# A change to a kernel

A Trainium2 kernel in Tile for eight cores. Each change is traced through the code before it is run; then its result is given, and at the end why.

## The inputs

From the reference program:

~~~python
kernel_name = 'mk_adj_preln_d1_adj_r2_1c4a02'
_drawn_inputs = setup_float32
def setup_float32(seed: int=0):
    np.random.seed(seed)
    _w = jnp.asarray
    def _rec_inputs():
        import jax
        import jax.numpy as jnp
        _gk = jax.random.key(0)
        x = 7.22e-05 + 1 * jax.random.normal(jax.random.fold_in(_gk, 1), (16, 512, 512), jnp.float32)
        _a = jax.random.bernoulli(jax.random.fold_in(_gk, 2), 0.03125, (16, 512, 512))
        _a = jnp.logical_or(_a, jnp.swapaxes(_a, -1, -2))
        _a = jnp.logical_or(_a, jnp.eye(512, dtype=bool))
        _af = _a.astype(jnp.float32)
        _af = _af * jax.random.uniform(jax.random.fold_in(_gk, 3), (16, 512, 512), jnp.float32, 0.05, 4.42607)
        adj = _af
        return (x, adj)
    x, adj = _rec_inputs()
    def _L0_gnn_setup():
        import jax, jax.numpy as jnp
        import numpy as np
        NUM_HEADS = 16
        key = jax.random.key(0)
        ks = jax.random.split(key, 7)
        B, N, D = (16, 256, 512)
        return {'x': jax.random.normal(ks[0], (B, N, D), dtype=jnp.float32), 'spatial_encoding': jax.random.normal(ks[1], (B, N, N), dtype=jnp.float32), 'edge_encoding': jax.random.normal(ks[2], (B, N, N), dtype=jnp.float32), 'Wq': jax.random.normal(ks[3], (D, D), dtype=jnp.float32) * D ** (-0.5), 'Wk': jax.random.normal(ks[4], (D, D), dtype=jnp.float32) * D ** (-0.5), 'Wv': jax.random.normal(ks[5], (D, D), dtype=jnp.float32) * D ** (-0.5), 'Wo': jax.random.normal(ks[6], (D, D), dtype=jnp.float32) * D ** (-0.5)}
    _L0_gnn_all = _L0_gnn_setup()
    _L0_gnn_in = {k: v for k, v in _L0_gnn_all.items() if k in ('Wq', 'Wk', 'Wv', 'Wo')}
    del _L0_gnn_all
    return {'x': x, 'adj': adj, 'L0_gnn_Wq': _L0_gnn_in['Wq'], 'L0_gnn_Wk': _L0_gnn_in['Wk'], 'L0_gnn_Wv': _L0_gnn_in['Wv'], 'L0_gnn_Wo': _L0_gnn_in['Wo']}
def setup_float32(seed=0):
    import zlib
    import numpy as np
    out = dict(_drawn_inputs(seed))
    spreads = {}
    factors = {'L0_gnn_Wq': 3.249, 'L0_gnn_Wk': 3.203}
    for name, (base, spread) in spreads.items():
        noise = np.random.default_rng([zlib.crc32(name.encode()), seed]).standard_normal(out[name].shape)
        drawn = base * np.exp(spread * noise) if base else spread * noise
        out[name] = jnp.asarray(drawn.astype(out[name].dtype))
    for name, factor in factors.items():
        out[name] = (out[name] * factor).astype(out[name].dtype)
    return out
def setup_inputs():
    return {k: jnp.asarray(v).astype(jnp.bfloat16) for k, v in setup_float32(0).items()}
~~~

## The kernel

This version passes the check below.

~~~python
import concourse.bass as bass
import concourse.mybir as mybir
import concourse.tile as tile
from concourse.libnrt import (
    PhysicalAddress,
    get_dma_mask_from_physical,
    logical_to_physical_core_id,
)
BF = mybir.dt.bfloat16
F32 = mybir.dt.float32
AF = mybir.ActivationFunctionType
ALU = mybir.AluOpType
ENG = mybir.EngineType
NB = 2
N = 512
D = 512
T = 4
G = 4
HPG = 4
HD = 32
SCALE = float(D) ** -0.5
EPS = 1e-5
def input_shard_spec():
    ax = ("core_a", "core_b", "hbm")
    return {"x": (ax, None, None), "adj": (ax, None, None)}
def kernel(tc, ins, outs):
    nc = tc.nc
    out = outs[0]
    x, adj = ins["x"], ins["adj"]
    wins = {k: ins["L0_gnn_W" + k] for k in "qkvo"}
    with (
        tc.sbuf_pool(name="const", bufs=1) as cp,
        tc.sbuf_pool(name="work", bufs=2) as wp,
        tc.psum_pool(name="ps", bufs=3) as ps,
    ):
        ident = cp.tile([128, 128], BF, name="ident")
        nc.gpsimd.memset(ident[:], 1.0)
        nc.gpsimd.affine_select(
            out=ident[:], in_=ident[:], compare_op=ALU.is_equal, fill=0.0,
            base=0, pattern=[[-1, 128]], channel_multiplier=1,
        )
        epsn = cp.tile([128, 1], F32, name="epsn")
        nc.gpsimd.memset(epsn[:], -0.5)
        chunks = [(0, 0, 4), (1, 0, 2), (1, 2, 2)]
        recv = [cp.tile([128, 7, L * D], BF, name=f"recv{i}") for i, (_, _, L) in enumerate(chunks)]
        xs = [cp.tile([128, T, D], BF, name=f"xs{b}") for b in range(NB)]
        an = [cp.tile([128, T, N], BF, name=f"an{b}") for b in range(NB)]
        wn = {k: cp.tile([128, 4, D], BF, name=f"wn_{k}", tag="wn", bufs=3) for k in "qkvo"}
        wt = {k: cp.tile([128, 4, D], BF, name=f"wt_{k}") for k in "qkvo"}
        def load_x(b, eng):
            for h in range(2):
                eng.dma_start(
                    out=xs[b][:, 2 * h:2 * h + 2, :],
                    in_=x[b].rearrange("(p t) d -> p t d", t=T)[:, 2 * h:2 * h + 2, :],
                )
        def load_w(k, eng):
            for h in range(2):
                eng.dma_start(
                    out=wn[k][:, 2 * h:2 * h + 2, :],
                    in_=wins[k].rearrange("(c p) d -> p c d", p=128)[:, 2 * h:2 * h + 2, :],
                )
        def load_adj(b, eng):
            eng.dma_start(out=an[b][:], in_=adj[b].rearrange("(p t) m -> p t m", t=T))
        load_x(0, nc.sync)
        load_w("q", nc.scalar)
        load_w("k", nc.sync)
        load_adj(0, nc.sync)
        load_w("v", nc.scalar)
        load_x(1, nc.sync)
        load_adj(1, nc.sync)
        load_w("o", nc.sync)
        va = [cp.tile([128, T, 16, HD + 1], BF, name=f"va{b}") for b in range(NB)]
        for b in range(NB):
            nc.gpsimd.memset(va[b][:, :, :, HD:HD + 1], 1.0)
        hT = [cp.tile([128, 4, N], BF, name=f"hT{b}", tag="hy", bufs=3) for b in range(NB)]
        ET = [cp.tile([128, T, N], BF, name=f"ET{b}") for b in range(NB)]
        qT = [[cp.tile([128, N], BF, name=f"qT{b}{g}") for g in range(G)] for b in range(NB)]
        kT = [[cp.tile([128, N], BF, name=f"kT{b}{g}") for g in range(G)] for b in range(NB)]
        osb = [cp.tile([128, T, D], BF, name=f"osb{b}") for b in range(NB)]
        oT = [[cp.tile([128, N], BF, name=f"oT{b}{g}") for g in range(G)] for b in range(NB)]
        ysb = [cp.tile([128, T, D], BF, name=f"y{b}", tag="hy", bufs=3) for b in range(NB)]
        def m_tile(dt=F32):
            return ps.tile([128, 2048 // mybir.dt.size(dt)], dt, name="m", tag="m", bufs=2)
        def transpose4(dst, srcs):
            pt = m_tile(BF)
            for i, s in enumerate(srcs):
                nc.tensor.transpose(pt[:, i * 128:(i + 1) * 128], s, ident[:])
            return pt[:, :512].rearrange("p (a b) -> p a b", a=4)
        def w_t(k, eb, on_act=False):
            pt = transpose4(None, [wn[k][:, eb, dk * 128:(dk + 1) * 128] for dk in range(4)])
            if on_act:
                nc.scalar.copy(wt[k][:, :, eb * 128:(eb + 1) * 128], pt)
            else:
                nc.vector.tensor_copy(wt[k][:, :, eb * 128:(eb + 1) * 128], pt)
        def layernorm(b):
            xh = wp.tile([128, T, D], BF, name="xh", tag="xh", bufs=1)
            st = wp.tile([128, T, 6], F32, name="st")
            mv = wp.tile([128, T, 2], F32, name="mv")
            rs = wp.tile([128, T], F32, name="rs")
            ve = wp.tile([128, T], F32, name="ve")
            nb = wp.tile([128, T], F32, name="nb")
            for t in range(T):
                nc.vector.bn_stats(st[:, t, :], xs[b][:, t, :])
            for t in range(T):
                nc.vector.bn_aggr(mv[:, t, :], st[:, t, :])
            nc.vector.tensor_scalar(ve[:], mv[:, :, 1], EPS, None, ALU.add)
            nc.gpsimd.tensor_tensor(rs[:], ve[:], epsn[:].to_broadcast([128, T]), ALU.pow)
            nc.vector.scalar_tensor_tensor(
                out=nb[:], in0=mv[:, :, 0], scalar=-1.0, in1=rs[:], op0=ALU.mult, op1=ALU.mult
            )
            for t in range(T):
                nc.gpsimd.tensor_scalar(
                    xh[:, t, :], xs[b][:, t, :], rs[:, t:t + 1], nb[:, t:t + 1], ALU.mult, ALU.add
                )
            for t in range(T):
                pt = transpose4(None, [xh[:, t, dk * 128:(dk + 1) * 128] for dk in range(4)])
                nc.vector.tensor_scalar(hT[b][:, :, t * 128:(t + 1) * 128], pt, 0.0, None, ALU.max)
        def adj_t(b, t):
            cols = an[b][:].rearrange("p t (q u) -> p t u q", u=T)
            pt = transpose4(None, [cols[:, tt, t, :] for tt in range(T)])
            nc.scalar.activation(
                ET[b][:, t, :].rearrange("p (a c) -> p a c", a=4), pt, AF.Exp, scale=2.0
            )
        def qk(b, g):
            for k, dst in (("q", qT), ("k", kT)):
                pm = m_tile()
                for dk in range(4):
                    nc.tensor.matmul(
                        pm[:], lhsT=wt[k][:, dk, g * 128:(g + 1) * 128], rhs=hT[b][:, dk, :],
                        start=dk == 0, stop=dk == 3,
                    )
                if k == "q":
                    nc.vector.tensor_scalar(dst[b][g][:], pm[:], SCALE, None, ALU.mult)
                else:
                    nc.vector.tensor_copy(dst[b][g][:], pm[:])
        def v_proj(b, t):
            pm = m_tile()
            for dk in range(4):
                nc.tensor.matmul(
                    pm[:], lhsT=hT[b][:, dk, t * 128:(t + 1) * 128], rhs=wt["v"][:, dk, :],
                    start=dk == 0, stop=dk == 3,
                )
            nc.vector.tensor_copy(
                va[b][:, t, :, :HD], pm[:].rearrange("p (h d) -> p h d", d=HD)
            )
        def scores(b, g, t0, L):
            W = 128 * L
            per = 512 // W
            P = [wp.tile([128, T, 2, W], BF, name="P", tag="P", bufs=4) for _ in range(2)]
            for u in range(T // per):
                for pair in range(2):
                    S = ps.tile([128, 2, 512], F32, name="S", tag="S", bufs=3)
                    with tc.high_priority():
                        for j in range(2):
                            h4 = pair * 2 + j
                            r = slice(h4 * HD, (h4 + 1) * HD)
                            for i in range(per):
                                mt = u * per + i
                                nc.tensor.matmul(
                                    S[:, j, i * W:(i + 1) * W],
                                    lhsT=kT[b][g][r, mt * 128:(mt + 1) * 128],
                                    rhs=qT[b][g][r, t0 * 128:t0 * 128 + W],
                                    start=True, stop=True, tile_position=(h4 * HD, 0),
                                )
                        pe = wp.tile([128, 2, per, W], BF, name="pe", tag="pe", bufs=4)
                        nc.scalar.activation(
                            pe[:], S[:].rearrange("p j (i w) -> p j i w", w=W), AF.Exp
                        )
                    for j in range(2):
                        nc.vector.tensor_tensor(
                            P[pair][:, u * per:(u + 1) * per, j, :],
                            pe[:, j, :, :],
                            ET[b][:, u * per:(u + 1) * per, t0 * 128:t0 * 128 + W],
                            ALU.mult,
                        )
            return P
        def pv(b, g, t0, L, P):
            for pair in range(2):
                om = m_tile()
                ov = om[:, :L * 2 * (HD + 1)].rearrange("p (l j c) -> p l j c", l=L, j=2)
                for l in range(L):
                    for j in range(2):
                        h = g * HPG + pair * 2 + j
                        for mt in range(T):
                            nc.tensor.matmul(
                                ov[:, l, j, :],
                                lhsT=P[pair][:, mt, j, l * 128:(l + 1) * 128],
                                rhs=va[b][:, mt, h, :],
                                start=mt == 0, stop=mt == T - 1,
                            )
                rec = wp.tile([128, L, 2, 1], F32, name="rec", tag="rec", bufs=4)
                nc.vector.reciprocal(rec[:], ov[:, :, :, HD:HD + 1])
                h0 = (g * HPG + pair * 2) * HD
                nc.vector.tensor_tensor(
                    osb[b][:, t0:t0 + L, h0:h0 + 2 * HD].rearrange("p l (j c) -> p l j c", j=2),
                    ov[:, :, :, :HD], rec[:].to_broadcast([128, L, 2, HD]), ALU.mult,
                )
            pt = m_tile(BF)
            for l in range(L):
                nc.tensor.transpose(
                    pt[:, l * 128:(l + 1) * 128],
                    osb[b][:, t0 + l, g * 128:(g + 1) * 128], ident[:],
                )
            nc.vector.tensor_copy(oT[b][g][:, t0 * 128:(t0 + L) * 128], pt[:, :L * 128])
        def out_proj(b, t):
            pm = m_tile()
            for g in range(G):
                nc.tensor.matmul(
                    pm[:], lhsT=oT[b][g][:, t * 128:(t + 1) * 128], rhs=wt["o"][:, g, :],
                    start=g == 0, stop=g == G - 1,
                )
            nc.vector.tensor_tensor(ysb[b][:, t, :], pm[:], xs[b][:, t, :], ALU.add)
        with tc.collective(
            replica_groups=[list(range(8))], shared_outs=[r[:] for r in recv], sems=len(chunks)
        ) as cc:
            def exchange(ci):
                b, t0, L = chunks[ci]
                mine = ysb[b][:, t0:t0 + L, :].rearrange("p t d -> p (t d)")
                for arm in tc.SwitchCoreId([ENG.Pool, ENG.SP], n=128):
                    lead = arm.logical - arm.logical % 8
                    root = logical_to_physical_core_id(lead, arm.node_id_4)
                    if arm.logical == lead:
                        total = 0
                        for r in range(1, 8):
                            other = logical_to_physical_core_id(lead + r, arm.node_id_4)
                            total += bin(get_dma_mask_from_physical(other, root)).count("1")
                        rows = out.rearrange("(r b) (p t) d -> r b p t d", b=NB, t=T)
                        nc.sync.dma_start(
                            out=rows[0, b, :, t0:t0 + L, :], in_=ysb[b][:, t0:t0 + L, :]
                        )
                        if ci == 0:
                            cc.wait_entry_barrier(synchronizes=[])
                        cc.wait_inc(cc.sems[ci], total, acquire=[recv[ci][:]])
                        for r in range(1, 8):
                            nc.sync.dma_start(
                                out=rows[r, b, :, t0:t0 + L, :],
                                in_=recv[ci][:, r - 1, :].rearrange("p (t d) -> p t d", t=L),
                            )
                    else:
                        pa = PhysicalAddress.from_phys(root, node_id=arm.node_id_4)
                        cc.remote_dma(
                            recv[ci][:, arm.logical - lead - 1, :], mine,
                            remote_sem=cc.sems[ci], pid=pa.pnc, routing_id=pa.rid,
                            dma_engine_mask=get_dma_mask_from_physical(int(arm) % 128, root),
                        )
            w_t("q", 0, True)
            w_t("k", 0, True)
            layernorm(0)
            qk(0, 0)
            for t in range(T):
                adj_t(0, t)
            for eb in range(4):
                w_t("v", eb, True)
            steps = [(0, g, 0, 4) for g in range(G)]
            for t0, L in ((0, 2), (2, 2)):
                steps += [(1, g, t0, L) for g in range(G)]
            pend = None
            for si, (b, g, t0, L) in enumerate(steps):
                P = scores(b, g, t0, L)
                if si == 0:
                    for t in range(T):
                        v_proj(0, t)
                if si < 3:
                    w_t("q", si + 1)
                    w_t("k", si + 1)
                    qk(0, si + 1)
                if si == 1:
                    layernorm(1)
                    for t in range(T):
                        adj_t(1, t)
                if si == 2:
                    for eb in range(4):
                        w_t("o", eb)
                if si == 3:
                    qk(1, 0)
                    for t in range(T):
                        v_proj(1, t)
                if 4 <= si < 7:
                    qk(1, si - 3)
                if pend is not None:
                    pv(*pend[1], pend[0])
                    pb, pg, pt0, pL = pend[1]
                    if pg == G - 1:
                        for t in range(pt0, pt0 + pL):
                            out_proj(pb, t)
                        exchange(chunks.index((pb, pt0, pL)))
                pend = (P, (b, g, t0, L))
            pv(*pend[1], pend[0])
            pb, pg, pt0, pL = pend[1]
            for t in range(pt0, pt0 + pL):
                out_proj(pb, t)
            exchange(len(chunks) - 1)
~~~

## The check

Each version is built for the chip and then run in the instruction-level simulator with its race detector on. The run must end, and the outputs must be finite and agree with the reference within bounds. A version can fail by a data race, a semaphore race, a deadlock, NaN or inf, wrong values, a read of memory that it has not written, or a refusal by the build. The simulator fills memory that was never written with NaN and refuses most reads of bytes that still belong to an earlier tile. Tile gives a tile its slot at its first write; tiles of one tag take their slots in the order in which the code first writes them, while other ready work may be reordered; a deadlock over slots is found when the kernel is built.

## Change 1, to the kernel above

~~~diff
--- before.py
+++ after.py
@@ -39,36 +39,37 @@
             out=ident[:], in_=ident[:], compare_op=ALU.is_equal, fill=0.0,
             base=0, pattern=[[-1, 128]], channel_multiplier=1,
         )
-        epsn = cp.tile([128, 1], F32, name="epsn")
-        nc.gpsimd.memset(epsn[:], -0.5)
+        epst = cp.tile([128, 1], F32, name="epst")
+        nc.gpsimd.memset(epst[:], EPS)
         chunks = [(0, 0, 4), (1, 0, 2), (1, 2, 2)]
         recv = [cp.tile([128, 7, L * D], BF, name=f"recv{i}") for i, (_, _, L) in enumerate(chunks)]
         xs = [cp.tile([128, T, D], BF, name=f"xs{b}") for b in range(NB)]
         an = [cp.tile([128, T, N], BF, name=f"an{b}") for b in range(NB)]
         wn = {k: cp.tile([128, 4, D], BF, name=f"wn_{k}", tag="wn", bufs=3) for k in "qkvo"}
         wt = {k: cp.tile([128, 4, D], BF, name=f"wt_{k}") for k in "qkvo"}
-        def load_x(b, eng):
-            for h in range(2):
-                eng.dma_start(
-                    out=xs[b][:, 2 * h:2 * h + 2, :],
-                    in_=x[b].rearrange("(p t) d -> p t d", t=T)[:, 2 * h:2 * h + 2, :],
-                )
-        def load_w(k, eng):
-            for h in range(2):
-                eng.dma_start(
-                    out=wn[k][:, 2 * h:2 * h + 2, :],
-                    in_=wins[k].rearrange("(c p) d -> p c d", p=128)[:, 2 * h:2 * h + 2, :],
-                )
+        def load_x(b, ts, eng):
+            eng.dma_start(
+                out=xs[b][:, ts, :], in_=x[b].rearrange("(p t) d -> p t d", t=T)[:, ts, :]
+            )
+        def load_w(k, cs, eng):
+            eng.dma_start(
+                out=wn[k][:, cs, :], in_=wins[k].rearrange("(c p) d -> p c d", p=128)[:, cs, :]
+            )
         def load_adj(b, eng):
             eng.dma_start(out=an[b][:], in_=adj[b].rearrange("(p t) m -> p t m", t=T))
-        load_x(0, nc.sync)
-        load_w("q", nc.scalar)
-        load_w("k", nc.sync)
+        load_x(0, slice(0, 1), nc.sync)
+        load_x(0, slice(1, 2), nc.scalar)
+        load_x(0, slice(2, 3), nc.sync)
+        load_x(0, slice(3, 4), nc.scalar)
+        load_w("q", slice(0, 1), nc.sync)
+        load_w("k", slice(0, 1), nc.scalar)
         load_adj(0, nc.sync)
-        load_w("v", nc.scalar)
-        load_x(1, nc.sync)
+        load_w("q", slice(1, 4), nc.sync)
+        load_w("k", slice(1, 4), nc.sync)
+        load_w("v", slice(0, 4), nc.sync)
+        load_x(1, slice(0, 4), nc.sync)
         load_adj(1, nc.sync)
-        load_w("o", nc.sync)
+        load_w("o", slice(0, 4), nc.sync)
         va = [cp.tile([128, T, 16, HD + 1], BF, name=f"va{b}") for b in range(NB)]
         for b in range(NB):
             nc.gpsimd.memset(va[b][:, :, :, HD:HD + 1], 1.0)
@@ -81,58 +82,63 @@
         ysb = [cp.tile([128, T, D], BF, name=f"y{b}", tag="hy", bufs=3) for b in range(NB)]
         def m_tile(dt=F32):
             return ps.tile([128, 2048 // mybir.dt.size(dt)], dt, name="m", tag="m", bufs=2)
-        def transpose4(dst, srcs):
+        def transpose_n(srcs):
             pt = m_tile(BF)
             for i, s in enumerate(srcs):
                 nc.tensor.transpose(pt[:, i * 128:(i + 1) * 128], s, ident[:])
-            return pt[:, :512].rearrange("p (a b) -> p a b", a=4)
-        def w_t(k, eb, on_act=False):
-            pt = transpose4(None, [wn[k][:, eb, dk * 128:(dk + 1) * 128] for dk in range(4)])
-            if on_act:
-                nc.scalar.copy(wt[k][:, :, eb * 128:(eb + 1) * 128], pt)
-            else:
-                nc.vector.tensor_copy(wt[k][:, :, eb * 128:(eb + 1) * 128], pt)
+            n = len(srcs)
+            return pt[:, :n * 128].rearrange("p (a b) -> p a b", a=n)
+        def evac(dst, src, on_act):
+            with tc.high_priority():
+                if on_act:
+                    nc.scalar.copy(dst, src)
+                else:
+                    nc.vector.tensor_copy(dst, src)
+        def w_t(k, eb, on_act=True):
+            pt = transpose_n([wn[k][:, eb, dk * 128:(dk + 1) * 128] for dk in range(4)])
+            evac(wt[k][:, :, eb * 128:(eb + 1) * 128], pt, on_act)
+        xh = [None, None]
         def layernorm(b):
-            xh = wp.tile([128, T, D], BF, name="xh", tag="xh", bufs=1)
+            xh[b] = wp.tile([128, T, D], BF, name="xh", tag="xh", bufs=1)
             st = wp.tile([128, T, 6], F32, name="st")
             mv = wp.tile([128, T, 2], F32, name="mv")
+            ln = wp.tile([128, T], F32, name="ln")
             rs = wp.tile([128, T], F32, name="rs")
-            ve = wp.tile([128, T], F32, name="ve")
-            nb = wp.tile([128, T], F32, name="nb")
             for t in range(T):
                 nc.vector.bn_stats(st[:, t, :], xs[b][:, t, :])
             for t in range(T):
                 nc.vector.bn_aggr(mv[:, t, :], st[:, t, :])
-            nc.vector.tensor_scalar(ve[:], mv[:, :, 1], EPS, None, ALU.add)
-            nc.gpsimd.tensor_tensor(rs[:], ve[:], epsn[:].to_broadcast([128, T]), ALU.pow)
-            nc.vector.scalar_tensor_tensor(
-                out=nb[:], in0=mv[:, :, 0], scalar=-1.0, in1=rs[:], op0=ALU.mult, op1=ALU.mult
-            )
+            nc.scalar.activation(ln[:], mv[:, :, 1], AF.Ln, bias=epst[:])
+            nc.scalar.activation(rs[:], ln[:], AF.Exp, scale=-0.5)
             for t in range(T):
-                nc.gpsimd.tensor_scalar(
-                    xh[:, t, :], xs[b][:, t, :], rs[:, t:t + 1], nb[:, t:t + 1], ALU.mult, ALU.add
-                )
-            for t in range(T):
-                pt = transpose4(None, [xh[:, t, dk * 128:(dk + 1) * 128] for dk in range(4)])
+                nc.vector.tensor_scalar(
+                    xh[b][:, t, :], xs[b][:, t, :], mv[:, t, 0:1], rs[:, t:t + 1],
+                    ALU.subtract, ALU.mult,
+                )
+        def h_t(b, t):
+            pt = transpose_n([xh[b][:, t, dk * 128:(dk + 1) * 128] for dk in range(4)])
+            with tc.high_priority():
                 nc.vector.tensor_scalar(hT[b][:, :, t * 128:(t + 1) * 128], pt, 0.0, None, ALU.max)
         def adj_t(b, t):
             cols = an[b][:].rearrange("p t (q u) -> p t u q", u=T)
-            pt = transpose4(None, [cols[:, tt, t, :] for tt in range(T)])
-            nc.scalar.activation(
-                ET[b][:, t, :].rearrange("p (a c) -> p a c", a=4), pt, AF.Exp, scale=2.0
-            )
-        def qk(b, g):
-            for k, dst in (("q", qT), ("k", kT)):
-                pm = m_tile()
-                for dk in range(4):
-                    nc.tensor.matmul(
-                        pm[:], lhsT=wt[k][:, dk, g * 128:(g + 1) * 128], rhs=hT[b][:, dk, :],
-                        start=dk == 0, stop=dk == 3,
-                    )
+            pt = transpose_n([cols[:, tt, t, :] for tt in range(T)])
+            with tc.high_priority():
+                nc.scalar.activation(
+                    ET[b][:, t, :].rearrange("p (a c) -> p a c", a=4), pt, AF.Exp, scale=2.0
+                )
+        def qk(k, b, g):
+            dst = (qT if k == "q" else kT)[b][g]
+            pm = m_tile()
+            for dk in range(4):
+                nc.tensor.matmul(
+                    pm[:], lhsT=wt[k][:, dk, g * 128:(g + 1) * 128], rhs=hT[b][:, dk, :],
+                    start=dk == 0, stop=dk == 3,
+                )
+            with tc.high_priority():
                 if k == "q":
-                    nc.vector.tensor_scalar(dst[b][g][:], pm[:], SCALE, None, ALU.mult)
+                    nc.vector.tensor_scalar(dst[:], pm[:], SCALE, None, ALU.mult)
                 else:
-                    nc.vector.tensor_copy(dst[b][g][:], pm[:])
+                    nc.vector.tensor_copy(dst[:], pm[:])
         def v_proj(b, t):
             pm = m_tile()
             for dk in range(4):
@@ -140,68 +146,62 @@
                     pm[:], lhsT=hT[b][:, dk, t * 128:(t + 1) * 128], rhs=wt["v"][:, dk, :],
                     start=dk == 0, stop=dk == 3,
                 )
-            nc.vector.tensor_copy(
-                va[b][:, t, :, :HD], pm[:].rearrange("p (h d) -> p h d", d=HD)
-            )
-        def scores(b, g, t0, L):
+            evac(va[b][:, t, :, :HD], pm[:].rearrange("p (h d) -> p h d", d=HD), True)
+        Ps = {}
+        def visit(b, g, t0, L, u):
             W = 128 * L
             per = 512 // W
-            P = [wp.tile([128, T, 2, W], BF, name="P", tag="P", bufs=4) for _ in range(2)]
-            for u in range(T // per):
+            P = wp.tile([128, HPG, per, W], BF, name="P", tag="P", bufs=10)
+            Ps[b, g, t0, u] = P
+            S = [ps.tile([128, 2, 512], F32, name="S", tag="S", bufs=3) for _ in range(2)]
+            with tc.high_priority():
+                for i in range(per):
+                    mt = u * per + i
+                    for h4 in range(HPG):
+                        r = slice(h4 * HD, (h4 + 1) * HD)
+                        nc.tensor.matmul(
+                            S[h4 // 2][:, h4 % 2, i * W:(i + 1) * W],
+                            lhsT=kT[b][g][r, mt * 128:(mt + 1) * 128],
+                            rhs=qT[b][g][r, t0 * 128:t0 * 128 + W],
+                            start=True, stop=True, tile_position=(h4 * HD, 0),
+                        )
                 for pair in range(2):
-                    S = ps.tile([128, 2, 512], F32, name="S", tag="S", bufs=3)
-                    with tc.high_priority():
-                        for j in range(2):
-                            h4 = pair * 2 + j
-                            r = slice(h4 * HD, (h4 + 1) * HD)
-                            for i in range(per):
-                                mt = u * per + i
-                                nc.tensor.matmul(
-                                    S[:, j, i * W:(i + 1) * W],
-                                    lhsT=kT[b][g][r, mt * 128:(mt + 1) * 128],
-                                    rhs=qT[b][g][r, t0 * 128:t0 * 128 + W],
-                                    start=True, stop=True, tile_position=(h4 * HD, 0),
-                                )
-                        pe = wp.tile([128, 2, per, W], BF, name="pe", tag="pe", bufs=4)
-                        nc.scalar.activation(
-                            pe[:], S[:].rearrange("p j (i w) -> p j i w", w=W), AF.Exp
+                    nc.scalar.activation(
+                        P[:, 2 * pair:2 * pair + 2, :, :],
+                        S[pair][:].rearrange("p j (i w) -> p j i w", w=W), AF.Exp,
+                    )
+            e = ET[b][:, u * per:(u + 1) * per, t0 * 128:t0 * 128 + W]
+            nc.vector.tensor_tensor(
+                P[:], P[:], e.unsqueeze(1).to_broadcast([128, HPG, per, W]), ALU.mult
+            )
+        def pv(b, g, t0, L, pair):
+            per = 4 // L
+            om = m_tile()
+            ov = om[:, :L * 2 * (HD + 1)].rearrange("p (l j c) -> p l j c", l=L, j=2)
+            for l in range(L):
+                for j in range(2):
+                    h4 = pair * 2 + j
+                    for mt in range(T):
+                        nc.tensor.matmul(
+                            ov[:, l, j, :],
+                            lhsT=Ps[b, g, t0, mt // per][:, h4, mt % per, l * 128:(l + 1) * 128],
+                            rhs=va[b][:, mt, g * HPG + h4, :],
+                            start=mt == 0, stop=mt == T - 1,
                         )
-                    for j in range(2):
-                        nc.vector.tensor_tensor(
-                            P[pair][:, u * per:(u + 1) * per, j, :],
-                            pe[:, j, :, :],
-                            ET[b][:, u * per:(u + 1) * per, t0 * 128:t0 * 128 + W],
-                            ALU.mult,
-                        )
-            return P
-        def pv(b, g, t0, L, P):
-            for pair in range(2):
-                om = m_tile()
-                ov = om[:, :L * 2 * (HD + 1)].rearrange("p (l j c) -> p l j c", l=L, j=2)
-                for l in range(L):
-                    for j in range(2):
-                        h = g * HPG + pair * 2 + j
-                        for mt in range(T):
-                            nc.tensor.matmul(
-                                ov[:, l, j, :],
-                                lhsT=P[pair][:, mt, j, l * 128:(l + 1) * 128],
-                                rhs=va[b][:, mt, h, :],
-                                start=mt == 0, stop=mt == T - 1,
-                            )
-                rec = wp.tile([128, L, 2, 1], F32, name="rec", tag="rec", bufs=4)
+            rec = wp.tile([128, L, 2, 1], F32, name="rec", tag="rec", bufs=4)
+            h0 = (g * HPG + pair * 2) * HD
+            with tc.high_priority():
                 nc.vector.reciprocal(rec[:], ov[:, :, :, HD:HD + 1])
-                h0 = (g * HPG + pair * 2) * HD
                 nc.vector.tensor_tensor(
                     osb[b][:, t0:t0 + L, h0:h0 + 2 * HD].rearrange("p l (j c) -> p l j c", j=2),
                     ov[:, :, :, :HD], rec[:].to_broadcast([128, L, 2, HD]), ALU.mult,
                 )
-            pt = m_tile(BF)
-            for l in range(L):
-                nc.tensor.transpose(
-                    pt[:, l * 128:(l + 1) * 128],
-                    osb[b][:, t0 + l, g * 128:(g + 1) * 128], ident[:],
-                )
-            nc.vector.tensor_copy(oT[b][g][:, t0 * 128:(t0 + L) * 128], pt[:, :L * 128])
+        def o_t(b, g, t0, L):
+            pt = transpose_n([osb[b][:, t0 + l, g * 128:(g + 1) * 128] for l in range(L)])
+            with tc.high_priority():
+                nc.vector.tensor_copy(
+                    oT[b][g][:, t0 * 128:(t0 + L) * 128].rearrange("p (a c) -> p a c", a=L), pt
+                )
         def out_proj(b, t):
             pm = m_tile()
             for g in range(G):
@@ -209,7 +209,8 @@
                     pm[:], lhsT=oT[b][g][:, t * 128:(t + 1) * 128], rhs=wt["o"][:, g, :],
                     start=g == 0, stop=g == G - 1,
                 )
-            nc.vector.tensor_tensor(ysb[b][:, t, :], pm[:], xs[b][:, t, :], ALU.add)
+            with tc.high_priority():
+                nc.vector.tensor_tensor(ysb[b][:, t, :], pm[:], xs[b][:, t, :], ALU.add)
         with tc.collective(
             replica_groups=[list(range(8))], shared_outs=[r[:] for r in recv], sems=len(chunks)
         ) as cc:
@@ -243,50 +244,61 @@
                             remote_sem=cc.sems[ci], pid=pa.pnc, routing_id=pa.rid,
                             dma_engine_mask=get_dma_mask_from_physical(int(arm) % 128, root),
                         )
-            w_t("q", 0, True)
-            w_t("k", 0, True)
-            layernorm(0)
-            qk(0, 0)
-            for t in range(T):
-                adj_t(0, t)
-            for eb in range(4):
-                w_t("v", eb, True)
-            steps = [(0, g, 0, 4) for g in range(G)]
-            for t0, L in ((0, 2), (2, 2)):
-                steps += [(1, g, t0, L) for g in range(G)]
-            pend = None
-            for si, (b, g, t0, L) in enumerate(steps):
-                P = scores(b, g, t0, L)
-                if si == 0:
-                    for t in range(T):
-                        v_proj(0, t)
-                if si < 3:
-                    w_t("q", si + 1)
-                    w_t("k", si + 1)
-                    qk(0, si + 1)
-                if si == 1:
-                    layernorm(1)
-                    for t in range(T):
-                        adj_t(1, t)
-                if si == 2:
-                    for eb in range(4):
-                        w_t("o", eb)
-                if si == 3:
-                    qk(1, 0)
-                    for t in range(T):
-                        v_proj(1, t)
-                if 4 <= si < 7:
-                    qk(1, si - 3)
-                if pend is not None:
-                    pv(*pend[1], pend[0])
-                    pb, pg, pt0, pL = pend[1]
-                    if pg == G - 1:
-                        for t in range(pt0, pt0 + pL):
-                            out_proj(pb, t)
-                        exchange(chunks.index((pb, pt0, pL)))
-                pend = (P, (b, g, t0, L))
-            pv(*pend[1], pend[0])
-            pb, pg, pt0, pL = pend[1]
-            for t in range(pt0, pt0 + pL):
-                out_proj(pb, t)
-            exchange(len(chunks) - 1)
+            fill = {
+                0: [("at", 0, 0), ("at", 0, 1), ("wt", "q", 1), ("wt", "k", 1)],
+                1: [("at", 0, 2), ("at", 0, 3), ("q", 0, 1)],
+                2: [("k", 0, 1), ("wt", "v", 0), ("wt", "v", 1)],
+                3: [("wt", "v", 2), ("wt", "v", 3), ("v", 0, 0)],
+                4: [("v", 0, 1), ("wt", "q", 2), ("wt", "k", 2)],
+                5: [("v", 0, 2), ("v", 0, 3)],
+                6: [("pv", 0, 0, 0, 4, 0), ("q", 0, 2)],
+                7: [("pv", 0, 0, 0, 4, 1), ("k", 0, 2), ("ot", 0, 0, 0, 4)],
+                8: [("wt", "q", 3), ("wt", "k", 3), ("ln", 1)],
+                9: [("pv", 0, 1, 0, 4, 0), ("q", 0, 3)],
+                10: [("pv", 0, 1, 0, 4, 1), ("k", 0, 3), ("ot", 0, 1, 0, 4)],
+                11: [("ht", 1, 0), ("ht", 1, 1), ("at", 1, 0), ("at", 1, 1)],
+                12: [("ht", 1, 2), ("ht", 1, 3), ("at", 1, 2), ("at", 1, 3)],
+                13: [("pv", 0, 2, 0, 4, 0), ("pv", 0, 2, 0, 4, 1)],
+                14: [("q", 1, 0), ("wt", "o", 0), ("wt", "o", 1), ("ot", 0, 2, 0, 4)],
+                15: [("k", 1, 0), ("wt", "o", 2), ("wt", "o", 3)],
+                16: [("q", 1, 1), ("v", 1, 0)],
+                17: [("k", 1, 1), ("pv", 0, 3, 0, 4, 0)],
+                18: [("q", 1, 2), ("pv", 0, 3, 0, 4, 1)],
+                19: [("k", 1, 2), ("ot", 0, 3, 0, 4), ("v", 1, 1)],
+                20: [("q", 1, 3), ("v", 1, 2)],
+                21: [("k", 1, 3), ("v", 1, 3)],
+                22: [("op", 0, 0), ("pv", 1, 0, 0, 2, 0), ("pv", 1, 0, 0, 2, 1)],
+                23: [("op", 0, 1), ("op", 0, 2), ("ot", 1, 0, 0, 2)],
+                24: [("op", 0, 3), ("ex", 0), ("pv", 1, 1, 0, 2, 0), ("pv", 1, 1, 0, 2, 1)],
+                25: [("pv", 1, 2, 0, 2, 0), ("pv", 1, 2, 0, 2, 1), ("ot", 1, 1, 0, 2)],
+                26: [("pv", 1, 3, 0, 2, 0), ("pv", 1, 3, 0, 2, 1), ("ot", 1, 2, 0, 2)],
+                27: [("ot", 1, 3, 0, 2), ("op", 1, 0)],
+                28: [("op", 1, 1), ("ex", 1), ("pv", 1, 0, 2, 2, 0), ("pv", 1, 0, 2, 2, 1)],
+                29: [("ot", 1, 0, 2, 2)],
+                30: [("pv", 1, 1, 2, 2, 0), ("pv", 1, 1, 2, 2, 1)],
+                31: [("ot", 1, 1, 2, 2), ("pv", 1, 2, 2, 2, 0), ("pv", 1, 2, 2, 2, 1),
+                     ("ot", 1, 2, 2, 2), ("pv", 1, 3, 2, 2, 0), ("pv", 1, 3, 2, 2, 1),
+                     ("ot", 1, 3, 2, 2), ("op", 1, 2), ("op", 1, 3), ("ex", 2)],
+            }
+            ops = {
+                "wt": w_t, "at": adj_t, "ht": h_t, "v": v_proj, "pv": pv, "ot": o_t,
+                "op": out_proj, "ex": exchange, "ln": layernorm,
+                "q": lambda b, g: qk("q", b, g), "k": lambda b, g: qk("k", b, g),
+            }
+            visits = [(0, g, 0, 4, u) for g in range(G) for u in range(4)]
+            visits += [(1, g, t0, 2, u) for t0 in (0, 2) for g in range(G) for u in range(2)]
+            with tc.manual_schedule(engines={ENG.PE}):
+                warm = m_tile()
+                for _ in range(40):
+                    nc.tensor.matmul(warm[:, :128], lhsT=ident[:], rhs=ident[:], start=True, stop=True)
+                w_t("q", 0)
+                w_t("k", 0)
+                layernorm(0)
+                for t in range(T):
+                    h_t(0, t)
+                qk("q", 0, 0)
+                qk("k", 0, 0)
+                for i, v in enumerate(visits):
+                    visit(*v)
+                    for f in fill[i]:
+                        ops[f[0]](*f[1:])
~~~

### Trace

**Step 1. The hunks, in order.**
- `epsn` (-0.5) becomes `epst`, memset to `EPS`.
- `load_x` and `load_w` take slices. The loads are recut over `nc.sync` and `nc.scalar`, over tiles `xs` and `wn` (tag "wn", 3 slots).
- `transpose4` becomes `transpose_n`, and `evac` raises the priority. Both use tag "m" (2 PSUM slots).
- `layernorm` computes `rs` with Ln and Exp on ScalarE, and `xh` in one VectorE op per `t`. `h_t` is split out.
- `adj_t` is unchanged in what it writes, `ET[b][:, t, :]`. `qk` is split by `k`.
- `scores` becomes `visit`: one `P` per (b, g, t0, u), tag "P" with 10 slots, two `S` per visit (tag "S", 3 slots), and `pe` removed.
- `pv` is split by pair, and `o_t` is split out.
- The driver becomes a prologue, 32 `visits` and a `fill` table, inside `tc.manual_schedule(engines={ENG.PE})`.

**Step 2. Loads.** The four `xs[0]` slices 0:1, 1:2, 2:3 and 3:4 cover T=4. `wn["q"]` and `wn["k"]` are covered by 0:1 and 1:4. `wn["o"]` is the fourth tile over three slots, so it needs q, k or v released. The last `w_t("v", 3)` is in `fill[3]`, and the last q and k reads are in `fill[8]`. The first read of `wn["o"]` is in `fill[14]`. Its DMA is the last input load on `nc.sync`, so it holds up no other load. This closes.

**Step 3. Layernorm operands.** `nc.scalar.activation(ln[:], mv[:, :, 1], AF.Ln, bias=epst[:])` gives ln(var+eps). `scale=-0.5` in the Exp then gives (var+eps)^-0.5. `epst` is [128,1] F32 and is written by a memset. The `tensor_scalar` takes `mv[:, t, 0:1]` and `rs[:, t:t + 1]`, both F32; the Trainium skill's page on DVE scalar operands requires two pointer scalars to share a dtype, and they do. The value is (x-mean)*rs, the same as before. `xh` has one slot: `layernorm(1)` in `fill[8]` follows all four `h_t(0, t)` of the prologue. This closes.

**Step 4. PSUM.** An `S` tile is 2*512*4 = 4096 bytes, two banks. Three take 6 banks and "m" takes 2, so 8 in all. Do row tiles share a bank? For h4 = 0, 1, 2, 3 the target is `S[0]` bank 0, `S[0]` bank 1, `S[1]` bank 0, `S[1]` bank 1. The four differ, and at per=2 the second `i` returns to the same row tile's own bank. The Trainium skill's PSUM page warns only of different row tiles in one bank × quadrant, so the new matmul order is sound there. The `warm` tile holds an "m" slot, is written 40 times and is never read, so nothing is spoiled.

**Step 5. P slots.** One `P` is 4*512*2 = 4096 bytes, so ten take 40 KiB. The former `P` (4 × 8 KiB) and `pe` (4 × 2 KiB) also took 40 KiB. Does visit i find the slot of visit i-10 free?
- Visit 10 needs P0, whose readers are in fills 6 and 7.
- Visit 14 needs P4, read in fills 9 and 10.
- Visit 18 needs P8, read in fill 13.
- Visit 22 needs P12, read in fills 17 and 18.
- Visit 26 needs P16, read in fill 22.
- Visit 28 needs P18, read in fill 24.
- Visit 30 needs P20, read in fill 25.

Each last reader lies earlier in PE order than the visit that needs the slot, so there is no cycle here.

**Step 6. Producers before consumers for q, k and v.** `qT[0][0]` and `kT[0][0]` come from the prologue.
- For g=1: `wt` in fill 0, q in fill 1, k in fill 2, used at visit 4.
- For g=2: fills 4, 6 and 7, used at visit 8.
- For g=3: fills 8, 9 and 10, used at visit 12.
- For b=1, g=0: `ht` in fills 11 and 12, q in 14, k in 15, used at visit 16. The later ones run 16/17, 18/19 and 20/21 before visits 18, 20 and 22.
- `va[0]` is complete in fill 5, before `pv` in fill 6. `va[1]` is complete in fill 21, before `pv` in fill 22.

These close.

**Step 7. Producers before consumers for ET.** Each visit ends with a read:
`e = ET[b][:, u * per:(u + 1) * per, t0 * 128:t0 * 128 + W]`, used by `nc.vector.tensor_tensor(P[:], P[:], e.unsqueeze(1)...)`.

Visit 0 is (0, 0, 0, 4, 0), so W=512, per=1, and the read is `ET[0][:, 0:1, 0:512]`. Who has written it? The prologue runs `w_t("q", 0)`, `w_t("k", 0)`, `layernorm(0)`, `h_t(0, t)`, `qk("q", 0, 0)` and `qk("k", 0, 0)`. None of them calls `adj_t`. The removed driver ran `for t in range(T): adj_t(0, t)` before its first scores, and that loop has gone.

The first writer of that row is `("at", 0, 0)` in `fill[0]`. The loop body is `visit(*v)` first, then `for f in fill[i]`. The read is therefore traced before the write.

**Step 8. Can ordering rescue it?** Dependencies come from the access history in the order traced. The read at visit 0 has no earlier write of `ET[0]`, so no wait for data can be made. The later write by `adj_t(0, 0)` becomes a write after a read, which pushes the write behind the multiply. `manual_schedule` names only PE, and nothing printed reverses a traced dependency. `ET[0]` also gets its slot at first write, and at the multiply no write has occurred.

**Step 9. Other ET reads.** Visit 1 reads row 1, written by `("at", 0, 1)` in fill 0. Visits 2 and 3 read rows 2 and 3, written in fill 1. For b=1, all rows are written in fills 11 and 12, and the first read is visit 16 (rows 0 and 1). Only visit 0 is early, by one place.

**Step 10. The tail.** `ot(0, 3)` in fill 19 precedes `op` in fill 22, and `ex 0` follows `("op", 0, 3)` in fill 24. `op(1, 0)` and `op(1, 1)` in fills 27 and 28 precede `ex 1`. The last `ot`, `op` and `ex 2` are in order in fill 31. For tag "hy", `ysb[1]` is the fourth tile over three slots; `hT[0]` is last read in fill 10, well before fill 27. These close.

**Step 11. Weighing.** The only fault found is the multiply in visit 0 reading `ET[0][:, 0, :]` before anything has written it, and it holds on every schedule. If the read were let through, NaN from unwritten memory would spread through `P` and `pv` to the output. The read itself comes first, though, and is of a tile with no write and no slot. The forecast is a failure as a read of unwritten memory, with NaN as the lesser possibility.

Verdict before the run: it reads memory that it has not written, or goes out of bounds (chance of passing: 4 in 100).

### Result

The version read memory that it had not written, or went out of bounds.

~~~text
concourse.bass_interp.WorkerFailure: Worker process crashed during simulation: 1 (exit code 1), 2 (exit code 1), 3 (exit code 1), 4 (exit code 1), 5 (exit code 1), 6 (exit code 1), 7 (exit code 1), 8 (exit code 1)
Worker 1 raised RuntimeError: Attempt to read data for sbuf tensor ET0_142 (id: 27) accessed memory that's uninitialized
(The other workers' errors are in this exception's `raised`, and on stderr.)
~~~

## Trying a fix

Step 7 names this fault: `ET0_142` is `ET[0]`, read by visit 0 before `("at", 0, 0)` writes row 0. The repair must trace that write first. Putting it in the prologue serves this one early read; step 9 clears the other rows.

~~~diff
--- before.py
+++ after.py
@@ -246,5 +246,5 @@
                         )
             fill = {
-                0: [("at", 0, 0), ("at", 0, 1), ("wt", "q", 1), ("wt", "k", 1)],
+                0: [("at", 0, 1), ("wt", "q", 1), ("wt", "k", 1)],
                 1: [("at", 0, 2), ("at", 0, 3), ("q", 0, 1)],
                 2: [("k", 0, 1), ("wt", "v", 0), ("wt", "v", 1)],
@@ -299,4 +299,5 @@
                 qk("q", 0, 0)
                 qk("k", 0, 0)
+                adj_t(0, 0)
                 for i, v in enumerate(visits):
                     visit(*v)
~~~

Row 0 is now written before visit 0's multiply, and rows 1 to 3 still come one fill or more before their reads. The moved transpose adds no tile; its load is already issued, and its "m" slot frees through ScalarE without needing visit 0. The P, `wn` and "hy" slots keep their order. What remains is a fault that the early crash hid, in the exchanges or the PE order, which seems unlikely. Chance of passing: 90 in 100.

The patched version passed the check.

The pass confirms that row 0 is written in time and that no second fault shows in the simulator; the patched version was not run on a chip. The patch cures the fault. Its place in TensorE's fixed order adds one thing beyond the missing order: visit 0's scores now also follow batch 0's first adjacency transpose, and so wait for that load. The code shows no other early reader.

## Why change 1 failed

Tile takes its dependencies from the history of accesses, in the order traced, so a read traced before its tile's first write has nothing to wait for. The previous kernel was protected by `for t in range(T): adj_t(0, t)` before its first scores.

A chip would be harmed (not run): by the code, mt 0 of heads 0 to 3 in batch 0 would be multiplied by whatever bytes SBUF held.

The trace in hindsight. The forecast was right. Step 7 decided it, by asking who writes `ET[0]` row 0 before visit 0; step 8 showed that no dependency could rescue the read.

Step 4 is false in "warns only of different row tiles": the PSUM page also warns of two engines on one bank × quadrant, and of a `first_mm` clearing another open group's bits. At per = 2 the second `start=True` does clear the bank's bits, harmlessly, since each scores group is one matmul.

The slot recounts in step 5 hold: P0 is last read in fill 7, before visit 10. The patched version's pass settles the doubts over PSUM and the tail for the simulator alone.

To carry over. When a prologue's producers are moved into a table of work run after each step, check for every step, the first included, that all the bytes it reads have a write traced earlier.
